# A change to a kernel

A Trainium2 kernel in raw Bass. Each change is traced through the code before it is run; then its result is given, and at the end why.

## The inputs

From the reference program:

~~~python
kernel_name = 'mk_vit_tower_d2_tok_img768_r4_2d0731'
~~~

The reference program's inputs, by name, type and shape:

~~~text
x: float32 [64, 3, 112, 112]
L0_tok_ln1_g: float32 [768]
L0_tok_ln1_b: float32 [768]
L0_tok_W: float32 [768, 192]
L0_tok_b: float32 [192]
L0_tok_ln2_g: float32 [192]
L0_tok_ln2_b: float32 [192]
L0_attn_W_qkv: float32 [192, 576]
L0_attn_b_qkv: float32 [576]
L0_attn_W_proj: float32 [192, 192]
L0_attn_b_proj: float32 [192]
L0_attn_W_gp: float32 [192, 49]
L0_attn_alpha: float32 [1]
L0_ffn_f_know: float32 [128, 192, 128]
L0_ffn_r_know: float32 [128, 128, 192]
L0_ffn_W_fk: float32 [192, 64]
L0_ffn_b_fk: float32 [64]
L0_ffn_W_rk: float32 [192, 64]
L0_ffn_b_rk: float32 [64]
L0_ffn_emb_fk: float32 [128, 64]
L0_ffn_emb_rk: float32 [128, 64]
L1_attn_qkv_w: float32 [576, 192]
L1_attn_qkv_b: float32 [576]
L1_attn_proj_w: float32 [192, 192]
L1_attn_proj_b: float32 [192]
L1_attn_temperature: float32 [1]
L1_ffn_switch_w: float32 [192, 8]
L1_ffn_switch_b: float32 [8]
L1_ffn_w1: float32 [8, 192, 768]
L1_ffn_b1: float32 [8, 768]
L1_ffn_w2: float32 [8, 768, 192]
L1_ffn_b2: float32 [8, 192]
~~~

## The kernel

This version passes the check below. Parts that the changes do not touch are left out, as marked.

~~~python
import itertools
import math
from contextlib import ExitStack
import concourse.bass as bass
from concourse import mybir
ALU = mybir.AluOpType
ACT = mybir.ActivationFunctionType
AX = mybir.AxisListType
F32 = mybir.dt.float32
I32 = mybir.dt.int32
U32 = mybir.dt.uint32
BF16 = mybir.dt.bfloat16
P = 128
IMAGES = 64
SEQ = 49
TOKENS = IMAGES * SEQ
TILES = -(-TOKENS // P)
PADDED = TILES * P
LAST = TOKENS - (TILES - 1) * P
GROUP = 5
TURNS = TILES // GROUP
D = 192
DH = D // 2
PATCH = 768
PCH = PATCH // P
PAIRS = IMAGES // 2
SLOT = 64
COLS = (IMAGES + 2) * SLOT
EPS = 1e-5
SCALE = float(D) ** -0.5
EXPERTS = 8
HIDDEN = 768
CAPACITY = int(1.25 * TOKENS / EXPERTS)
EXPERT_SLOTS = -(-CAPACITY // P) * P
MOE_SLOTS = EXPERTS * EXPERT_SLOTS
QSTRIDE = SEQ + 32
# ... lines 37 to 42 stand in the diff
WINDOW = P
SLOTS = 4 * TOKENS
SLOT_TILES = SLOTS // P
SLOT_COLS = SLOTS + WINDOW
STEPS = SLOT_TILES + NEURONS - 1
LOADS = 15
W_RING = 10
X_RING = 8
O_RING = 8
class Program:
    def __init__(self, nc, ctx):
        self.nc, self.ctx = nc, ctx
        self.of_stage, self.cleared = [], []
        self.software = {name: [nc.alloc_semaphore(f"{name}{i}") for i in range(n)] for name, n in (
            ("feat_gathered", X_RING), ("feat_sent", O_RING), ("rest_gathered", X_RING), ("rest_sent", O_RING),
            ("moe_sent", 1), ("ex_stored", 2), ("fin_gathered", GROUP))}
    def sb(self, name, shape, dt=F32):
        return self.ctx.enter_context(self.nc.sbuf_tensor(name, shape, dt))
    def bank(self, name):
        return self.ctx.enter_context(self.nc.psum_tensor(name, [P, 512], F32))
    def lasting(self, name):
        return self.nc.alloc_semaphore(name)
    def sem(self, name):
        self.of_stage.append(self.nc.alloc_semaphore(name))
        return self.of_stage[-1]
    def stage(self, build, *args):
        self.of_stage = []
        build(self.nc, self, *args)
        for sem in self.cleared:
            self.nc.release_semaphore(sem)
        nums = sorted(sem.num for sem in self.of_stage)
        for _, run in itertools.groupby(enumerate(nums), lambda at: at[1] - at[0]):
            run = [num for _, num in run]
            self.nc.gpsimd.sem_clear(range(run[0], run[-1] + 1))
        self.cleared = self.of_stage
def row_to_all(dram_row, n, parts=P):
    return dram_row.rearrange("(a n) -> a n", a=1).broadcast_to([parts, n])
def lasting_semaphores(p, m):
    s = m.sems
    for n in ("c_attn0", "c_ffn0", "c_attn1", "c_moe", "c_qkv1", "c_fill_moe", "out_stored"):
        s[n] = p.lasting(n)
def load_patches(sp, m, a):
    s = m.sems
    for g in range(TURNS):
        t0 = g * GROUP
        n = GROUP if g < TURNS - 1 else GROUP - 1
        sp.dma_start(m.x_all[:, t0:t0 + n, :],
# ... lines 90 to 103 left out
def set_constants(pool, m):
# ... lines 105 to 111 left out
    pool.affine_select(out=m.ident[:, :], in_=m.ident[:, :], compare_op=ALU.not_equal, fill=1.0,
                       base=0, pattern=[[-1, P]], channel_multiplier=1).then_inc(s["c_ident"], 1)
def load_later(sp, m, a):
# ... lines 115 to 140 left out
    for dst, src in ((m.w_proj1[:, :, :], half(a["L1_attn_proj_w"])),
                     (m.b_qk1[:, :], a["L1_attn_qkv_b"][:, 0:4]), (m.b_v1[:, :], a["L1_attn_qkv_b"][:, 4:6]),
                     (m.r_bproj1[:, :], row_to_all(a["L1_attn_proj_b"], D)),
                     (m.score_scale[:, :], row_to_all(a["L1_attn_temperature"], 1)),
# ... lines 145 to 147 left out
def clear_expert_slots(sp, m):
    sp.dma_start(m.moe_in[0:MOE_SLOTS, :].rearrange("(t q) d -> q t d", q=P),
                 m.zeros[:, 0:D].unsqueeze(1).broadcast_to([P, MOE_SLOTS // P, D])).then_inc(m.sems["c_fill_moe"], 16)
# ... lines 151 to 163 left out
        ins = dve.bn_stats(bn[:, j, :], m.h[:, tiles(g * GROUP + j), :])
# ... lines 165 to 167 left out
        ins = dve.bn_aggr(m.mv_group[:, j, :], bn[:, j, :])
# ... lines 169 to 205 left out
def front(nc, p, m, a):
# ... lines 207 to 230 left out
    with nc.Block() as block:
# ... lines 232 to 237 left out
        def _(dve):
# ... lines 239 to 270 left out
            def centre(g):
                dve.wait_ge(y_step, 2 * g + 2)
                for t in range(g * GROUP, (g + 1) * GROUP):
                    ins = dve.scalar_tensor_tensor(m.h[:, t, :], m.h[:, t, :], m.mv2[:, t, 0:1], m.r_g2[:, :], ALU.subtract,
# ... lines 275 to 364 left out
        def _(pe):
# ... lines 366 to 383 left out
            for columns, bank, done in ((m.g1, m.bank[6], means_ready), (m.b1, m.bank[7], bias_ready)):
                for c in range(PCH):
                    mm = pe.matmul(bank[:, 0:D], columns[:, c:c + 1].broadcast_to([P, P]), m.w_tok[:, c, :],
# ... lines 387 to 403 left out
class LayerNorm:
# ... lines 405 to 413 left out
    def rows(self, dve, g):
        m = self.m
        dve.wait_ge(self.rstd_step, 2 * g + 2)
        for j in range(GROUP):
            now = tiles(g * GROUP + j)
            dve.tensor_scalar(one(m.xn[:, now, :]), one(m.h[:, now, :]), one(m.mv[:, now, 0:1]), m.rstd[:, now],
                              ALU.subtract, ALU.mult).then_inc(self.xn_ready, 1)
# ... lines 421 to 447 left out
class Projection:
    PER = 8
    N = PER * SEQ
    def __init__(self, p, m, name, w, bias, loaded, lifted):
        self.m, self.w, self.bias, self.loaded, self.lifted = m, w, bias, loaded, lifted
# ... lines 453 to 473 left out
    def take(self, act, g):
# ... lines 475 to 477 left out
        for c in self.turns(g):
            at = QSTRIDE - SEQ + c * self.PER * QSTRIDE
            for o in range(4):
# ... lines 481 to 486 left out
                act.activation(out, got, ACT.Identity, bias=self.bias[:, o:o + 1]).then_inc(self.out, 1)
class GroupProjection:
    PER = 8
    N = PER * SEQ
    def __init__(self, p, m, lifted, banks):
        self.m, self.lifted, self.banks = m, lifted, banks
        self.ready, self.out, self.scaled = [p.sem("qk0_" + n) for n in ("ready", "out", "scaled")]
# ... lines 494 to 498 left out
    def scale_bias(self, pool):
        m = self.m
        pool.wait_ge(m.sems["c_attn0"], m.n_attn0)
        pool.tensor_scalar(m.b_qk0[:, 2:4], m.b_qk0[:, 2:4], SCALE, None, ALU.mult).then_inc(self.scaled, 1)
    def spread(self, act, c):
        m = self.m
        for h in range(2):
            act.activation(m.kg[:, c, h, :, SEQ:2 * SEQ], m.w_gp[:, h, :].unsqueeze(1).broadcast_to([DH, self.PER, SEQ]), ACT.Copy)
# ... lines 507 to 518 left out
    def take(self, act, c, o):
        m = self.m
        if c == 0 and o == 0:
            act.wait_ge(self.scaled, 1)
# ... lines 523 to 525 left out
        if o < 2:
            act.activation(m.qd[:, c, o, :], got, ACT.Identity, bias=m.b_qk0[:, o:o + 1]).then_inc(self.out, 1)
        else:
            act.activation(m.kg[:, c, o - 2, :, 0:SEQ], got.rearrange("q (i k) -> q i k", k=SEQ),
                           ACT.Identity, bias=m.b_qk0[:, o:o + 1], scale=SCALE).then_inc(self.out, 1)
def group_attention(nc, p, m):
    s = m.sems
    (scores_ready, peaks, lowered, exp_ready, sums, inverses, probs_ready, v_ready, v_out, groups_turned, groups_out,
     group_ready, mixed, weights_ready, weights_turned, weights_out, heads_ready, heads_out, gate, cleared) = [
        p.sem("a0_" + n) for n in (
            "scores_ready", "peaks", "lowered", "exp_ready", "sums", "inverses", "probs_ready", "v_ready", "v_out",
            "groups_turned", "groups_out", "group_ready", "mixed", "weights_ready", "weights_turned", "weights_out",
            "heads_ready", "heads_out", "gate", "cleared")]
    STEPS = IMAGES // 8
    W = 2 * SEQ
    with ExitStack() as mem:
        sb = lambda n, shape: mem.enter_context(nc.sbuf_tensor("a0_" + n, shape, F32))
        at = [2 * PADDED + 4 * IMAGES * SEQ]
        def area(*shape):
            n = math.prod(shape)
            at[0] += n
            assert at[0] <= 6 * COLS
            return m.arena[:, at[0] - n:at[0]].rearrange(
                "q (a b c) -> q a b c", a=shape[0], b=shape[1]) if len(shape) == 3 else m.arena[:, at[0] - n:at[0]]
# ... lines 550 to 559 left out
        total = sb("total", [P, 8])
        inverse = sb("inverse", [P, 8])
# ... lines 562 to 564 left out
        with nc.Block() as block:
# ... lines 566 to 569 left out
            def _(pe):
# ... lines 571 to 573 left out
                def scores(g):
                    if g:
                        pe.wait_ge(lowered, g)
# ... lines 577 to 583 left out
                    mm.then_inc(scores_ready, 1)
                def values(g):
                    for u in range(4):
# ... lines 587 to 594 left out
                        if u % 2:
                            mm.then_inc(v_ready, 1)
# ... lines 597 to 623 left out
                def heads(g):
                    pe.wait_ge(weights_out, g + 1)
                    if g:
                        pe.wait_ge(heads_out, 2 * g)
                    for k in range(2):
                        for c in range(2):
                            for b in range(2):
                                for half in range(2):
                                    q = slice(half * SLOT, half * SLOT + SEQ)
                                    at = k * P + b * SLOT
                                    to = (c * 4 + 2 * k + b) * SEQ
                                    mm = pe.matmul(O[half][0:DH, to:to + SEQ], v[q, g % 2, 2 * k + b, c * DH:(c + 1) * DH],
                                                   weights_t[q, at:at + SEQ], start=True, stop=True)
                    mm.then_inc(heads_ready, 1)
                pe.wait_ge(s["c_attn0"], m.n_attn0)
                for g in range(STEPS):
# ... lines 640 to 644 left out
                    if g:
                        heads(g - 1)
                    products(g)
                turn_weights(STEPS - 1)
                heads(STEPS - 1)
            @block.gpsimd
            def _(pool):
                pool.memset(group[:, :, :, :], 0.0).then_inc(cleared, 1)
                pool.memset(weights[:, :, :, :], 0.0).then_inc(cleared, 1)
            @block.vector
            def _(dve):
# ... lines 656 to 662 left out
                dve.wait_ge(cleared, 2)
                every = lambda x: x[:, :].unsqueeze(2).broadcast_to([P, 8, SEQ])
                merged = lambda x: x[:, :, :, :].rearrange("q p k c -> q (p k) c")
                def shifted(g):
                    dve.wait_ge(scores_ready, g + 1)
                    dve.reduce_max(peak[:, :], scores_of, AX.X).then_inc(peaks, 1)
                    dve.wait_ge(peaks, g + 1)
                    if g:
                        dve.wait_ge(exp_ready, g)
                    dve.tensor_tensor(merged(low), scores_of, every(peak), ALU.subtract).then_inc(lowered, 1)
                def take_values(g, u):
                    dve.wait_ge(v_ready, 2 * g + u + 1)
                    if g >= 2:
                        dve.wait_ge(heads_ready, g - 1)
                    dve.tensor_tensor(v[:, g % 2, 2 * u:2 * u + 2, :],
                                      V[u][:, 0:2 * D].rearrange("q (u d) -> q u d", u=2),
                                      m.r_bv0[:, :].unsqueeze(1).broadcast_to([P, 2, D]), ALU.add).then_inc(v_out, 1)
                def normalise(g):
                    dve.wait_ge(exp_ready, g + 1)
                    dve.reduce_sum(total[:, :], merged(e), AX.X).then_inc(sums, 1)
                    dve.wait_ge(sums, g + 1)
                    dve.reciprocal(inverse[:, :], total[:, :]).then_inc(inverses, 1)
                    dve.wait_ge(inverses, g + 1)
                    of = inverse[:, :].rearrange("q (p k) -> q p k", k=2)
                    if g >= 2:
                        dve.wait_ge(groups_turned, g - 1)
                    for k, to in ((1, group), (0, probs)):
                        dve.tensor_tensor(to[:, g % 2, :, 0:SEQ], e[:, :, k, :],
                                          of[:, :, k:k + 1].broadcast_to([P, 4, SEQ]), ALU.mult).then_inc(probs_ready, 1)
# ... lines 692 to 712 left out
            def _(act):
                act.wait_ge(s["c_attn0"], m.n_attn0)
                act.activation(a_col[:, 0:1], m.alpha[:, :], ACT.Exp, scale=-1.0).then_inc(gate, 1)
# ... lines 716 to 720 left out
                def exps(g):
                    act.wait_ge(lowered, g + 1)
                    if g:
                        act.wait_ge(probs_ready, 2 * g)
                    act.activation(e[:, :, :, :], low[:, :, :, :], ACT.Exp).then_inc(exp_ready, 1)
# ... lines 726 to 730 left out
                def lift_heads(g):
                    act.wait_ge(heads_ready, g + 1)
                    images = m.at[:, :, 8 * g * SEQ:8 * (g + 1) * SEQ].rearrange("q c (k h b) -> q c k h b", k=2, h=2)
                    for half in range(2):
                        for c in range(2):
                            ins = act.activation(
                                images[:, c, :, half, :],
                                O[half][0:DH, c * 4 * SEQ:(c + 1) * 4 * SEQ].rearrange("q (k b) -> q k b", k=2), ACT.Copy)
                        ins.then_inc(heads_out, 1)
                for g in range(STEPS):
                    if g:
                        lift_weights(g - 1)
                    exps(g)
                    lift_groups(g)
                    if g:
                        lift_heads(g - 1)
                lift_weights(STEPS - 1)
                lift_heads(STEPS - 1)
def output_projection(nc, p, m, name, heads, w, r_bias, w_next=None):
# ... lines 750 to 752 left out
    with nc.Block() as block:
        @block.tensor
        def _(pe):
            def project(g):
                for t in range(g * GROUP, (g + 1) * GROUP):
                    if t >= GROUP:
                        pe.wait_ge(added, t - GROUP + 1)
                    for h in range(2):
                        mm = pe.matmul(m.bank[t % GROUP][:, 0:D], heads[:, h, t * P:(t + 1) * P], w[:, h, :],
# ... lines 762 to 778 left out
        def _(pool):
            with pool.Fori(0, TURNS) as g:
                rows = m.h[:, tiles(g * GROUP, GROUP), :]
                pool.tensor_tensor(rows, rows, r_bias[:, :].unsqueeze(1).broadcast_to([P, GROUP, D]), ALU.add)\
# ... lines 783 to 804 left out
def route(nc, p, m):
    (z_ready, z_out, logits_ready, top, index, shifted, exp_done, mark, four_set, hot, hot_turned, hot_out, less, e4, dsum,
     denom, inverse, passed) = [p.sem("route_" + n) for n in (
         "z_ready", "z_out", "logits_ready", "top", "index", "shifted", "exp_done", "mark", "four_set", "hot",
         "hot_turned", "hot_out", "less", "e4", "dsum", "denom", "inverse", "passed")]
    N = PADDED // 8
    stored = p.sem("route_stored")
    with ExitStack() as mem:
# ... lines 813 to 817 left out
        total = sb("total", [P, TILES, 2])
# ... lines 819 to 823 left out
        with nc.Block() as block:
# ... lines 825 to 856 left out
            def _(act):
                with act.Fori(0, 4) as c:
                    for b in range(2):
                        act.wait_ge(z_ready, 2 * c + b + 1)
                        act.activation(zt[:, bass.ds((2 * c + b) * N, N)], m.bank[b][:, 0:N], ACT.Identity,
                                       bias=m.b_route[:, :]).then_inc(z_out, 1)
                def tile(g, b):
                    t = 2 * g + b
                    for r in range(2):
                        act.wait_ge(shifted, t + 1)
                        act.wait_ge(exp_done, 4 * g)
                        act.activation(scratch[:, b, r, :], m.bank[2 * b + r][:, 0:P], ACT.Exp,
                                       bias=one(shift[:, tiles(t), r:r + 1]),
                                       accum_out=one(total[:, tiles(t), r:r + 1])).then_inc(exp_done, 1)
# ... lines 871 to 876 left out
                act.activation(m.w4[:, :, :, :], m.w4[:, :, :, :], ACT.Exp).then_inc(e4, 1)
            @block.vector
            def _(dve):
                dve.memset(four[:, :, :, :], LOWEST).then_inc(four_set, 1)
                dve.wait_ge(four_set, 1)
                def tile(g, b):
# ... lines 883 to 892 left out
                    dve.tensor_tensor(m.w4[:, tiles(t), :, :].rearrange("q a r k -> q (a r) k"), top8[:, b, :, 0:4],
                                      top8[:, b, :, 0:1].broadcast_to([P, 2, 4]), ALU.subtract).then_inc(less, 1)
# ... lines 895 to 909 left out
                dve.reduce_sum(sum4[:, :, :], m.w4[:, :, :, :], AX.X).then_inc(dsum, 1)
                dve.wait_ge(dsum, 1)
                dve.scalar_tensor_tensor(sum4[:, :, :], total[:, :, :], 1e-8, sum4[:, :, :], ALU.mult,
                                         ALU.add).then_inc(denom, 1)
                dve.wait_ge(denom, 1)
                dve.reciprocal(sum4[:, :, :], sum4[:, :, :]).then_inc(inverse, 1)
                dve.wait_ge(inverse, 1)
                dve.tensor_tensor(m.w4[:, :, :, :], m.w4[:, :, :, :],
                                  sum4[:, :, :].unsqueeze(3).broadcast_to([P, TILES, 2, 4]), ALU.mult)
class ProjectionBias:
    def __init__(self, p, m):
        self.m = m
        self.ready, self.scaled = [p.sem("pb_" + n) for n in ("ready", "scaled")]
    def product(self, pe):
        m = self.m
        pe.wait_ge(m.sems["c_attn1"], m.n_attn1)
        for h in range(2):
            mm = pe.matmul(m.bank[7][:, 0:D], m.b_v1[:, h:h + 1].broadcast_to([DH, P]), m.w_proj1[:, h, :],
                           start=(h == 0), stop=(h == 1))
        mm.then_inc(self.ready, 1)
    def add(self, dve):
        m = self.m
        dve.wait_ge(m.sems["c_attn1"], m.n_attn1)
        dve.tensor_scalar(m.score_scale[:, :], m.score_scale[:, :], 0.01, None, ALU.max).then_inc(self.scaled, 1)
        dve.wait_ge(self.scaled, 1)
        dve.reciprocal(m.score_scale[:, :], m.score_scale[:, :]).then_inc(self.scaled, 1)
        dve.wait_ge(self.scaled, 2)
        dve.tensor_scalar(m.score_scale[:, :], m.score_scale[:, :], float(HEAD) ** -0.5, None, ALU.mult)
        dve.wait_ge(self.ready, 1)
        dve.tensor_tensor(m.r_bproj1[:, :], m.r_bproj1[:, :], m.bank[7][:, 0:D], ALU.add)
class SlotOrder:
    GROUPS = TILES // GROUP
    BANKS = (2, 3, 4, 5, 6)
    def __init__(self, p, m, r, area, sb):
        self.m, self.r = m, r
        (self.cleared, self.counted, self.step, self.incl_ready, self.masked, self.turned, self.zmax, self.split,
         self.hot, self.placed, self.table_read, self.begun_ready, self.steps_ready, self.stepped, self.listed, self.spread, self.before_ready,
         self.found) = [
            p.sem(f"order{r}_" + n) for n in (
                "cleared", "counted", "step", "incl_ready", "masked", "turned", "zmax", "split", "hot", "placed",
# ... lines 950 to 956 left out
        self.before = area(2 * P).rearrange("q (a n) -> q a n", a=2)
# ... lines 958 to 965 left out
    def vector(self, dve):
# ... lines 967 to 984 left out
        dve.scalar_tensor_tensor(self.before[:, 1, :], m.bank[7][:, P:2 * P], need[:, 1:2], self.before[:, 0, :], ALU.is_lt,
# ... lines 986 to 988 left out
        then(dve.tensor_tensor(off[:, :], incl[:, 1:2], need[:, 1:2], ALU.subtract))
        dve.scalar_tensor_tensor(cum[:, 0:TOKENS], cum[:, 0:TOKENS], off[:, :], chosen[:, 0:TOKENS], ALU.add,
                                 ALU.mult).then_inc(self.masked, 1)
# ... lines 992 to 1020 left out
        then(dve.tensor_tensor(self.first[:, :], incl[:, 0:1], need[:, 0:1], ALU.subtract))
        dve.scalar_tensor_tensor(m.neuron[:, 3:4], need[:, 0:1], float(WINDOW), need[:, 1:2], ALU.mult, ALU.subtract)
        dve.tensor_scalar(self.begun[:, 0, :], m.iota[:, 0:STEPS], self.first[:, :], None, ALU.is_ge)
        dve.tensor_scalar(self.begun[:, 1, :], m.iota[:, 0:STEPS], incl[:, 0:1], None, ALU.is_ge).then_inc(self.begun_ready, 1)
# ... lines 1025 to 1029 left out
    def count(self, pe):
        m = self.m
        pe.wait_ge(self.counted, 1)
        pe.transpose(m.bank[7][:, P:2 * P], self.need[:, 1:2].broadcast_to([P, P]), m.ident[:, :]).then_inc(self.spread, 1)
        pe.wait_ge(self.before_ready, 1)
        pe.matmul(m.bank[7][:, 0:2], self.before[:, 1, :], self.need[:, :], start=True, stop=True).then_inc(self.incl_ready, 1)
        pe.wait_ge(self.masked, 1)
# ... lines 1037 to 1065 left out
def neuron_order_weights(dve, m, area, then):
# ... lines 1067 to 1072 left out
    then(dve.tensor_tensor(pairs4[:, :, :, :], idx.unsqueeze(2).broadcast_to(G4), idx_at.unsqueeze(3).broadcast_to(G4),
                           ALU.is_equal))
    then(dve.tensor_tensor(pairs4[:, :, :, :], pairs4[:, :, :, :], w.unsqueeze(2).broadcast_to(G4), ALU.mult))
    then(dve.reduce_sum(w_new[:, :, :], pairs4[:, :, :, :], AX.X))
# ... lines 1077 to 1097 left out
        _, values = self.nc.values_load_multi_w_load_instructions(
            self.m.steps[kind:kind + 1, self.r, i * LOADS:(i + 1) * LOADS], engines=[engine], min_val=0, max_val=limit,
            skip_runtime_bounds_check_because="SlotOrder clips owners and beginnings")
# ... lines 1101 to 1194 left out
def neuron_layers(nc, p, m, a):
    at = [TILES * D]
    def area(n):
        at[0] += n
        assert at[0] <= SLOT_COLS
        return m.tail[:, at[0] - n:at[0]]
    m.index_at = area(TILES * 8).rearrange("q (t r k) -> q t r k", r=2, k=4)
    bias = ProjectionBias(p, m)
    cleared, reordered = p.sem("feat_cleared"), p.sem("feat_reordered")
    with ExitStack() as mem:
# ... lines 1205 to 1211 left out
        with nc.Block() as block:
# ... lines 1213 to 1227 left out
            def _(dve):
                order[0].vector(dve)
                dve.memset(m.wide[:, :, SLOTS:SLOT_COLS], 0.0).then_inc(cleared, 1)
# ... lines 1231 to 1237 left out
                bias.add(dve)
                windows.place(dve, None)
                sums.add(dve)
                dve.memset(m.tail[:, SLOTS:SLOT_COLS], 0.0).then_inc(cleared, 1)
                restore.place(dve, None)
            @block.tensor
            def _(pe):
# ... lines 1245 to 1247 left out
                pe.wait_ge(cleared, 1)
                done = 0
                for t in range(SLOT_TILES):
# ... lines 1251 to 1253 left out
                    if t == 2 * (TILES + GROUP):
                        order[1].list_steps(pe)
                        pe.wait_ge(order[1].stepped, 1)
                        bias.product(pe)
# ... lines 1258 to 1261 left out
                pe.wait_ge(cleared, 2)
# ... lines 1263 to 1286 left out
def weighted_sum(dve, m, out, rows, t, r, step, before, summed, add):
    for k in range(4):
# ... lines 1289 to 1296 left out
        else:
            ins.then_inc(summed, 1)
class FeatureSums:
    def __init__(self, p, m, sent):
        self.m, self.sent = m, sent
        self.loaded = [p.sem(f"sums_loaded{g}") for g in range(TURNS)]
        self.weighted, self.halved, self.summed, self.stored = [p.sem("sums_" + n) for n in (
            "weighted", "halved", "summed", "stored")]
# ... lines 1305 to 1311 left out
    def add(self, dve):
        m = self.m
        for g in range(TURNS):
            dve.wait_ge(self.loaded[g], 16 if g < TURNS - 1 else 48)
            rows = self.rows[:, g * GROUP:(g + 1) * GROUP, :, :]
            w = m.w4[:, tiles(g * GROUP, GROUP), 0, :].unsqueeze(3).broadcast_to([P, GROUP, 4, NEURONS])
# ... lines 1318 to 1321 left out
            dve.tensor_tensor(m.hidden[:, g * GROUP:(g + 1) * GROUP, :], rows[:, :, 0, :], rows[:, :, 1, :], ALU.add)\
                .then_inc(self.summed, 1)
    def store(self, sp):
        m = self.m
        for g in range(TURNS):
            sp.wait_ge(self.summed, g + 1)
            sp.dma_start(m.hidden_rows[g * GROUP * P:(g + 1) * GROUP * P, :].rearrange("(t q) d -> q t d", q=P),
                         m.hidden[:, g * GROUP:(g + 1) * GROUP, :]).then_inc(self.stored, 16)
def combine_restored(nc, p, m, a):
    loaded = [p.sem(f"comb1_loaded{j}") for j in range(GROUP)]
    step, summed, part, aggregated, stats, passed = [p.sem("comb1_" + n) for n in (
        "step", "summed", "part", "aggregated", "stats", "passed")]
# ... lines 1334 to 1336 left out
    with nc.Block() as block:
        def load(eng, t):
            if t >= GROUP:
                eng.wait_ge(summed, t - GROUP + 1)
            load_parts(eng, m.rk_parts, rows[:, t % GROUP:t % GROUP + 1, :], t, 1, loaded[t % GROUP])
        @block.sync
        def _(sp):
            for t in range(TILES):
                load(sp, t)
                if t == GROUP:
                    sp.dma_start(m.w_qkv1[:, :, :], a["L1_attn_qkv_w"].rearrange("(h q) n -> q h n", h=2))\
                        .then_inc(m.sems["c_qkv1"], 16)
        @block.gpsimd
        def _(pool):
            for g in range(TURNS):
                ln.rstd(pool, g)
        @block.vector
        def _(dve):
            def group(g):
                for j in range(GROUP):
                    t = g * GROUP + j
                    dve.wait_ge(loaded[j], 16 * g + 16 if t < TILES - 1 else 16 * g + 32)
                    weighted_sum(dve, m, m.h[:, t, :], rows[:, j, :].rearrange("q (k n) -> q k n", k=4), t, 1, step, 3 * t,
                                 summed, True)
                row_statistics(dve, m, m.mv, g, (summed, g * GROUP + GROUP), part, aggregated, stats, passed)
            qk.clear_gaps(dve)
            for g in range(TURNS):
                group(g)
                if g:
                    ln.rows(dve, g - 1)
            ln.rows(dve, TURNS - 1)
        @block.tensor
        def _(pe):
            for g in range(TURNS):
                ln.turn(pe, g)
                qk.project(pe, g)
        @block.scalar
        def _(act):
            for g in range(TURNS):
                ln.lift(act, g)
                qk.take(act, g)
def images_of(t):
    return range(t * P // SEQ, min(IMAGES, -(-(t + 1) * P // SEQ)))
def first_tile(a):
    return a * SEQ // P
def last_tile(a):
    return ((a + 1) * SEQ - 1) // P
class SparseAttention:
    NH, HB = HEADS, HEADS // 2
    KEYS = HB * SEQ
    PART = 32
# ... lines 1388 to 1405 stand in the diff
        self.top_b = by_head(area(NH * 8))
# ... lines 1407 to 1412 stand in the diff
        self.S = [(m.bank[0], m.bank[1]), (m.bank[2], m.bank[3])]
        self.PT, self.V = (m.bank[4], m.bank[5]), (m.bank[6], m.bank[7])
        self.O = m.bank[5][:, 2 * P:4 * P]
    def scores(self, pe, t):
        m, KEYS, PART = self.m, self.KEYS, self.PART
        pe.wait_ge(self.k_blocks, images_of(t)[-1] + 1)
        if t >= 2:
            pe.wait_ge(self.scores_out, t - 1)
        parts = range(-(-(min(TOKENS, (t + 1) * P) - t * P) // PART))
        of = [range((t * P + g * PART) // SEQ, min(IMAGES, -(-(t * P + (g + 1) * PART) // SEQ))) for g in parts]
        for c in range(2):
            for n in range(2):
                for g in parts:
                    if n < len(of[g]):
                        a = of[g][n]
                        at = PART + a * QSTRIDE + t * P + g * PART - a * SEQ
                        mm = pe.matmul(self.S[t % 2][c][g * PART:(g + 1) * PART, 0:KEYS], m.q1[:, c, at:at + PART],
                                       self.kb[:, a % self.K_RING, c, :], start=(n == 0), stop=(n == len(of[g]) - 1))
        mm.then_inc(self.scores_ready, 1)
    def values(self, pe, a):
        m = self.m
        if a >= 2:
            pe.wait_ge(self.v_blocks, a - 1)
        wv = m.w_qkv1[:, :, 2 * D:3 * D]
        for c in range(2):
            for e in range(2):
                mm = pe.matmul(self.V[a % 2][e * SLOT:(e + 1) * SLOT, 0:D], m.xt[:, c, a * SEQ:a * SEQ + SLOT], wv[:, c, :],
                               start=(c == 0), stop=(c == 1))
        mm.then_inc(self.v_ready, 1)
    def turn_probs(self, pe, t):
        pe.wait_ge(self.scaled, t + 1)
        if t:
            pe.wait_ge(self.heads_out, t)
        for j in range(self.HB):
            mm = pe.transpose(self.PT[j // 4][:, (j % 4) * P:(j % 4 + 1) * P],
                              self.kept[t % 2][:, 2 * j:2 * j + 2, :].rearrange("q h k -> q (h k)"), self.m.ident[:, :])
        mm.then_inc(self.probs_turned, 1)
    def heads(self, pe, t):
        PART = self.PART
        pe.wait_ge(self.probs_out, t + 1)
        pe.wait_ge(self.v_blocks, images_of(t)[-1] + 1)
        for a in images_of(t):
            lo, hi = max(0, a * SEQ - t * P), min(P, (a + 1) * SEQ - t * P)
            for c in range(2):
                for jj in range(3):
                    mm = pe.matmul(self.O[jj * PART:(jj + 1) * PART, c * P + lo:c * P + hi],
                                   self.vb[:, a % self.V_RING, 3 * c + jj, :], self.pt[:, 3 * c + jj, lo:hi],
                                   start=True, stop=True)
        mm.then_inc(self.heads_ready, 1)
    def block(self, pool, a):
        m = self.m
        if a >= self.K_RING:
            pool.wait_ge(self.scores_ready, last_tile(a - self.K_RING) + 1)
        for c in range(2):
            ins = pool.tensor_tensor(self.kb[:, a % self.K_RING, c, :].rearrange("q (h k) -> q h k", h=self.HB),
                                     m.k1[:, c, a * SEQ:(a + 1) * SEQ].unsqueeze(1).broadcast_to([DH, self.HB, SEQ]),
                                     m.head_mask[:, :].unsqueeze(2).broadcast_to([DH, self.HB, SEQ]), ALU.mult)
        ins.then_inc(self.k_blocks, 1)
    def clear(self, pool):
        for x in self.kept:
# ... lines 1473 to 1490 stand in the diff
        pool.tensor_tensor(kept, kept, self.total[t % 2].unsqueeze(2).broadcast_to([P, self.NH, SEQ]), ALU.mult)\
            .then_inc(self.scaled, 1)
    def select(self, dve, t):
        u = t % 2
        half = [range(n * self.HB, (n + 1) * self.HB) for n in range(2)]
        def largest(top, x, n, done):
            for h in half[n]:
                ins = dve.max(top[:, h, :], x[:, h, :])
            ins.then_inc(done, 1)
        def without(top, x, n, done):
            for h in half[n]:
                ins = dve.match_replace(self.work[:, h, :], top[:, h, :], x[:, h, :], LOWEST)
# ... lines 1503 to 1509 stand in the diff
            dve.wait_ge(self.top1, 2 * t + n + 1).then_inc(self.passed, 1)
            without(self.top_a[u], self.sc[u], n, self.rest1)
        for n in range(2):
            dve.wait_ge(self.rest1, 2 * t + n + 1).then_inc(self.passed, 1)
            largest(self.top_b, self.work, n, self.top2)
# ... lines 1515 to 1522 stand in the diff
        if t:
# ... lines 1524 to 1539 stand in the diff
        act.activation(m.values, m.zeros[:, 0:1].broadcast_to([P, self.V_RING * self.HB * self.PART]), ACT.Copy)\
            .then_inc(self.v_cleared, 1)
        act.wait_ge(self.v_cleared, 1)
# ... lines 1543 to 1557 stand in the diff
            act.wait_ge(self.heads_ready, last_tile(a - self.V_RING) + 1)
        for e in range(2):
            q = slice(e * SLOT, (e + 1) * SLOT)
            src = self.V[a % 2][q, 0:D].rearrange("q (j e d) -> q j e d", j=self.HB, e=2)
            ins = act.activation(self.vb[q, a % self.V_RING, :, e * HEAD:(e + 1) * HEAD], src[:, :, e, :], ACT.Copy)
        ins.then_inc(self.v_blocks, 1)
    def lift_probs(self, act, t):
        act.wait_ge(self.probs_turned, t + 1)
        act.wait_ge(self.heads_ready, t)
        act.activation(self.pt[:, 0:4, :], self.PT[0][:, :].rearrange("q (j n) -> q j n", j=4), ACT.Copy)
        act.activation(self.pt[:, 4:6, :], self.PT[1][:, 0:2 * P].rearrange("q (j n) -> q j n", j=2), ACT.Copy)\
            .then_inc(self.probs_out, 1)
    def lift_heads(self, act, t):
        n = min(P, TOKENS - t * P)
        act.wait_ge(self.heads_ready, t + 1)
        act.activation(self.m.at1[:, :, t * P:t * P + n],
                       self.O[0:DH, :].rearrange("q (c n) -> q c n", c=2)[:, :, 0:n], ACT.Copy)\
            .then_inc(self.heads_out, 1)
def sparse_attention(nc, p, m):
    at = [0]
    def area(n):
        at[0] += n
        assert at[0] <= TILES * D
        return m.tail[:, at[0] - n:at[0]]
    attend = SparseAttention(p, m, area, m.tail[:, TILES * D + 2 * PADDED:SLOT_COLS])
    new = [[a for a in images_of(t) if first_tile(a) == t] for t in range(TILES)]
    with nc.Block() as block:
# ... lines 1585 to 1634 stand in the diff
             "valued", "back_turned", "counted", "before_ready")
    step, less, exp_ready, spread, turned, rows_out, enough, over_ready, valued, back_turned, \
        counted, before_ready = [p.sem("moe_" + n) for n in names]
    at = [0]
    def area(n):
        at[0] += n
        assert at[0] <= 6 * COLS
        return m.arena[:, at[0] - n:at[0]]
    E = EXPERTS
    C = P // E
    by_expert = lambda x: x.rearrange("q (t e) -> q t e", e=E)
    logits, probs, first = [by_expert(area(TILES * E)) for _ in range(3)]
    equal_all = by_expert(area(2 * C * E))
    equal = equal_all[:, 0:TILES, :]
    halves_q = area(2 * P).rearrange("q (u e c) -> q u e c", u=2, e=E)
    low, total, route = [area(TILES) for _ in range(3)]
    spread_q = area(TILES * P).rearrange("q (t e c) -> q t e c", t=TILES, e=E)
    rows, above_all = [area(PADDED) for _ in range(2)]
    halves, above, level, run = [area(2 * P) for _ in range(4)]
    lo, thr, count, over, room, level_at, part, before = [area(1) for _ in range(8)]
    value_all = area(2 * C)
    value = value_all[:, 0:TILES]
    BANKS = -(-TILES // 4)
    T8 = [P, TILES, E]
    with nc.Block() as block:
        @block.tensor
        def _(pe):
            pe.wait_ge(spread, 1)
            for t in range(TILES):
                mm = pe.transpose(m.bank[t // 4][:, (t % 4) * P:(t % 4 + 1) * P],
                                  spread_q[:, t, :, :].rearrange("q e c -> q (e c)"), m.ident[:, :])
                mm.then_inc(turned, 1)
            pe.wait_ge(rows_out, 1)
            for u in range(2):
                mm = pe.transpose(m.bank[0][:, u * P:(u + 1) * P], halves_q[:, u, :, :].rearrange("q e c -> q (e c)"),
                                  m.ident[:, :])
            mm.then_inc(turned, 1)
            for n in range(ROUNDS):
                pe.wait_ge(enough, n + 1)
                pe.matmul(m.bank[7][:, 0:1], m.group_ones[:, :], over, start=True, stop=True).then_inc(over_ready, 1)
            for n, weights in enumerate((m.group_ones, m.group_before, m.group_before)):
                pe.wait_ge(counted, n + 1)
                pe.matmul(m.bank[7][:, 0:1], weights[:, :], count, start=True, stop=True).then_inc(before_ready, 1)
            pe.wait_ge(valued, 1)
            for u in range(2):
                mm = pe.transpose(m.bank[0][:, u * P:(u + 1) * P], level[:, u * P:(u + 1) * P], m.ident[:, :])
            mm.then_inc(back_turned, 1)
        @block.scalar
        def _(act):
            act.wait_ge(less, 1)
            act.activation(probs, probs, ACT.Exp).then_inc(exp_ready, 1)
# ... lines 1686 to 1692 left out
        def _(dve):
# ... lines 1694 to 1699 left out
            then(dve.tensor_tensor(logits, m.bank[7][:, 0:TILES * E].rearrange("q (t e) -> q t e", e=E),
                                   m.r_switch[:, :].unsqueeze(1).broadcast_to(T8), ALU.add))
            then(dve.reduce_max(low, logits, AX.X))
            dve.tensor_tensor(probs, logits, low.unsqueeze(2).broadcast_to(T8), ALU.subtract).then_inc(less, 1)
            dve.wait_ge(exp_ready, 1)
            then(dve.reduce_sum(total, probs, AX.X))
            then(dve.reciprocal(total, total))
            then(dve.tensor_tensor(probs, probs, total.unsqueeze(2).broadcast_to(T8), ALU.mult))
            then(dve.reduce_max(m.prob_max[:, :], probs, AX.X))
            best = m.prob_max[:, :].unsqueeze(2).broadcast_to(T8)
            expert = m.iota[:, 0:E].unsqueeze(1).broadcast_to(T8)
            then(dve.tensor_tensor(equal, probs, best, ALU.is_lt))
            dve.memset(equal_all[:, TILES:2 * C, :], 0.0)
            then(dve.scalar_tensor_tensor(first, equal, float(E), expert, ALU.mult, ALU.add))
            then(dve.tensor_reduce(route, first, AX.X, ALU.min))
            then(dve.tensor_tensor(equal, expert, route.unsqueeze(2).broadcast_to(T8), ALU.is_equal))
# ... lines 1716 to 1718 left out
            dve.tensor_copy(spread_q.rearrange("q t e c -> q (t e) c"), equal.rearrange("q t e -> q (t e)").unsqueeze(2).broadcast_to([P, TILES * E, C]))\
# ... lines 1720 to 1724 left out
            for r in range(ROUNDS):
                width /= C
                then(dve.scalar_tensor_tensor(thr, m.threshold[:, 0:1], width, lo, ALU.mult, ALU.add))
                then(dve.tensor_scalar(above_all[:, now], rows[:, now], thr, None, ALU.is_ge, ALU.add, accum_out=count))
                dve.tensor_scalar(over, count, float(CAPACITY), None, ALU.is_ge).then_inc(enough, 1)
# ... lines 1730 to 1733 left out
            then(dve.tensor_tensor(level_at, lo, level_at, ALU.subtract))
            dve.tensor_scalar(above, halves, lo, None, ALU.is_gt, ALU.add, accum_out=count).then_inc(counted, 1)
            dve.wait_ge(before_ready, 1)
            then(dve.tensor_scalar(room, m.bank[7][:, 0:1], -1.0, float(CAPACITY), ALU.mult, ALU.add))
            dve.tensor_scalar(level, halves, level_at, None, ALU.is_equal, ALU.add, accum_out=count).then_inc(counted, 1)
# ... lines 1739 to 1741 left out
            then(dve.tensor_tensor(room, room, m.bank[7][:, 0:1], ALU.subtract))
            then(dve.scalar_tensor_tensor(level, run, room, level, ALU.is_le, ALU.mult))
            then(dve.tensor_tensor(above, above, level, ALU.add))
            dve.reduce_sum(count, above, AX.X).then_inc(counted, 1)
# ... lines 1746 to 1750 left out
            then(dve.reduce_max(value_all.rearrange("q (c u) -> q u c", u=2),
                                m.bank[0][:, 0:2 * P].rearrange("q (u e c) -> q u c e", u=2, e=E), AX.X))
# ... lines 1753 to 1759 left out
            dve.tensor_tensor(m.scale_out[:, :], m.prob_max[:, :], m.scale_xn[:, :], ALU.subtract)
# ... lines 1761 to 1770 left out
def experts(nc, p, m, a):
# ... lines 1772 to 1778 left out
    def area(parts, n):
        at[0] += n
        assert at[0] <= 6 * COLS
        return m.arena[0:parts, at[0] - n:at[0]]
# ... lines 1783 to 1796 left out
    with nc.Block() as block:
# ... lines 1798 to 1864 left out
        def _(act):
            with act.Fori(0, EXPERTS // 2) as g:
                for u in range(2):
                    e = 2 * g + u
                    act.wait_ge(o_ready, ST * e)
                    for f in range(FC):
                        act.wait_ge(h_ready, FC * e + f + 1)
                        act.activation(hid[:, f, :], m.bank[2 + f % 2][:, :], ACT.Gelu,
                                       bias=m.b_up[:, bass.ds(e, 1), f]).then_inc(h_out, 1)
# ... lines 1874 to 1938 left out
def build(nc, a, out):
    with ExitStack() as ctx:
# ... lines 1941 to 2000 left out
        m.score_scale = p.sb("score_scale", [P, 1])
# ... lines 2002 to 2086 left out
~~~

## The check

Each version is built for the chip and then run in the instruction-level simulator with its race detector on. The run must end, and the outputs must be finite and agree with the reference within bounds. A version can fail by a data race, a semaphore race, a deadlock, NaN or inf, wrong values, a read of memory that it has not written, or a refusal by the build. The simulator fills memory that was never written with NaN and refuses most reads of bytes that still belong to an earlier tile. The race detector takes semaphore waits and drains, with what follows from them, as order. Queue order serves between TensorE's matmuls and transposes, except in the row-tile case below; on another engine it does not order a compute instruction's write after an earlier compute instruction's read, whatever the distance. It also counts as data races, when nothing orders them, two engines on one PSUM bank and 32-partition quadrant, reads included; two matmuls from different row tiles of one tiling mode into one bank and quadrant; and two Pool instructions in which different Q7 cores both read or both write the same 16 partitions, the cores being counted from each operand's start partition. A wait on an engine's compute instruction covers its earlier compute instructions. Most reads of SBUF or PSUM bytes last written under another tensor's name are refused, padding included.

## Change 1, to the kernel above

~~~diff
--- before.py
+++ after.py
@@ -37,6 +37,7 @@
 ROUNDS = 7
 HEADS = 12
 HEAD = D // HEADS
+DROPPED = -1e36
 LOWEST, HIGHEST = -3.0e38, 3.0e38
 R2 = 64
 NEURONS = 128
@@ -1388,18 +1389,18 @@
     K_RING, V_RING = 4, 7
     def __init__(self, p, m, area, after_xn):
         self.m = m
-        names = ("k_blocks", "scores_ready", "scores_out", "top1", "rest1", "top2", "rest2", "top3", "lowered", "exp_ready",
-                 "masked", "kept_ready", "summed", "inverse", "scaled", "cleared", "v_ready", "v_cleared", "v_blocks",
+        names = ("k_blocks", "scores_ready", "scores_out", "top1", "rest1", "top2", "rest2", "top3", "offset", "filled", "exp_ready",
+                 "masked", "inverse", "scaled", "cleared", "v_ready", "v_cleared", "v_blocks",
                  "probs_turned", "probs_out", "heads_ready", "heads_out", "passed")
         (self.k_blocks, self.scores_ready, self.scores_out, self.top1, self.rest1, self.top2, self.rest2, self.top3,
-         self.lowered, self.exp_ready, self.masked, self.kept_ready, self.summed, self.inverse, self.scaled, self.cleared,
+         self.offset, self.filled, self.exp_ready, self.masked, self.inverse, self.scaled, self.cleared,
          self.v_ready, self.v_cleared, self.v_blocks, self.probs_turned, self.probs_out, self.heads_ready, self.heads_out,
          self.passed) = [
             p.sem("a1_" + n) for n in names]
         NH, HB, KEYS = self.NH, self.HB, self.KEYS
         by_head = lambda x: x.rearrange("q (h k) -> q h k", h=NH)
         self.work = by_head(area(NH * SEQ))
-        self.ex = [by_head(area(NH * SEQ)) for _ in range(2)]
+        self.filled_sc = [by_head(area(NH * SEQ)) for _ in range(2)]
         self.sc = [by_head(area(NH * SEQ)) for _ in range(2)]
         self.mask = [by_head(area(NH * SEQ // 2).bitcast(BF16)) for _ in range(2)]
         self.top_a = [by_head(area(NH * 8)) for _ in range(2)]
@@ -1407,6 +1408,7 @@
         self.top_c = by_head(area(NH * 8))
         self.kept = [by_head(after_xn[:, 0:NH * SLOT]), by_head(area(NH * SLOT))]
         self.total = [area(NH) for _ in range(2)]
+        self.least = [area(NH) for _ in range(2)]
         self.pt = m.spare[:, 0:HB * P].rearrange("q (j n) -> q j n", j=HB)
         self.kb = m.ring[0:DH, 12 * D:12 * D + 2 * self.K_RING * KEYS].rearrange("q (u c n) -> q u c n", u=self.K_RING, c=2)
         self.vb = m.values.rearrange("q (u j c) -> q u j c", u=self.V_RING, j=HB)
@@ -1473,18 +1475,20 @@
             pool.memset(x[:, :, SEQ:SLOT], 0.0).then_inc(self.cleared, 1)
         pool.memset(self.m.at1[:, :, TOKENS:PADDED], 0.0).then_inc(self.cleared, 1)
         pool.wait_ge(self.cleared, 3)
-    def lower(self, pool, t):
+    def offsets(self, pool, t):
+        u, m = t % 2, self.m
         pool.wait_ge(self.top1, 2 * t + 2)
         if t >= 2:
-            pool.wait_ge(self.kept_ready, t - 1)
-        pool.tensor_tensor(self.ex[t % 2], self.sc[t % 2], self.top_a[t % 2][:, :, 0:1].broadcast_to([P, self.NH, SEQ]),
-                           ALU.subtract).then_inc(self.lowered, 1)
-    def keep(self, pool, t):
-        pool.wait_ge(self.exp_ready, t + 1)
+            pool.wait_ge(self.exp_ready, t - 1)
+        pool.tensor_scalar(self.least[u], self.top_a[u][:, :, 0], m.score_scale[:, 0:1], -1.0, ALU.mult, ALU.mult)\
+            .then_inc(self.offset, 1)
+    def fill(self, pool, t):
+        u = t % 2
         pool.wait_ge(self.masked, t + 1)
         if t >= 2:
-            pool.wait_ge(self.probs_turned, t - 1)
-        pool.tensor_tensor(self.kept[t % 2][:, :, 0:SEQ], self.ex[t % 2], self.mask[t % 2], ALU.mult).then_inc(self.kept_ready, 1)
+            pool.wait_ge(self.exp_ready, t - 1)
+        pool.scalar_tensor_tensor(self.filled_sc[u], self.mask[u], DROPPED, self.sc[u], ALU.mult, ALU.add)\
+            .then_inc(self.filled, 1)
     def scale(self, pool, t):
         kept = self.kept[t % 2][:, :, 0:SEQ]
         pool.wait_ge(self.inverse, t + 1)
@@ -1503,7 +1507,7 @@
             ins.then_inc(done, 1)
         dve.wait_ge(self.scores_out, t + 1).then_inc(self.passed, 1)
         if t >= 2:
-            dve.wait_ge(self.lowered, t - 1)
+            dve.wait_ge(self.offset, t - 1)
         for n in range(2):
             largest(self.top_a[u], self.sc[u], n, self.top1)
         for n in range(2):
@@ -1515,8 +1519,6 @@
         for n in range(2):
             dve.wait_ge(self.top2, 2 * t + n + 1).then_inc(self.passed, 1)
             without(self.top_b, self.work, n, self.rest2)
-        if t:
-            self.sum(dve, t - 1)
         for n in range(2):
             dve.wait_ge(self.rest2, 2 * t + n + 1).then_inc(self.passed, 1)
             largest(self.top_c, self.work, n, self.top3)
@@ -1524,16 +1526,11 @@
             self.invert(dve, t - 1)
         dve.wait_ge(self.top3, 2 * t + 2)
         if t >= 2:
-            dve.wait_ge(self.kept_ready, t - 1)
-        dve.tensor_tensor(self.mask[u], self.sc[u], self.top_c[:, :, 7:8].broadcast_to([P, self.NH, SEQ]), ALU.is_ge)\
+            dve.wait_ge(self.filled, t - 1)
+        dve.tensor_tensor(self.mask[u], self.sc[u], self.top_c[:, :, 7:8].broadcast_to([P, self.NH, SEQ]), ALU.is_lt)\
             .then_inc(self.masked, 1)
-    def sum(self, dve, t):
-        dve.wait_ge(self.kept_ready, t + 1)
-        if t >= 2:
-            dve.wait_ge(self.scaled, t - 1)
-        dve.reduce_sum(self.total[t % 2], self.kept[t % 2][:, :, 0:SEQ], AX.X).then_inc(self.summed, 1)
     def invert(self, dve, t):
-        dve.wait_ge(self.summed, t + 1)
+        dve.wait_ge(self.exp_ready, t + 1)
         dve.reciprocal(self.total[t % 2], self.total[t % 2]).then_inc(self.inverse, 1)
     def set_values(self, act):
         m = self.m
@@ -1543,15 +1540,22 @@
     def lift_scores(self, act, t):
         act.wait_ge(self.scores_ready, t + 1)
         if t >= 2:
-            act.wait_ge(self.masked, t - 1)
-            act.wait_ge(self.lowered, t - 1)
+            act.wait_ge(self.filled, t - 1)
         for c in range(2):
             ins = act.activation(self.sc[t % 2][:, c * self.HB:(c + 1) * self.HB, :],
                                  self.S[t % 2][c][:, 0:self.KEYS].rearrange("q (h k) -> q h k", h=self.HB), ACT.Copy)
         ins.then_inc(self.scores_out, 1)
     def exps(self, act, t):
-        act.wait_ge(self.lowered, t + 1)
-        act.activation(self.ex[t % 2], self.ex[t % 2], ACT.Exp, scale=self.m.score_scale[:, 0:1]).then_inc(self.exp_ready, 1)
+        u = t % 2
+        act.wait_ge(self.filled, t + 1)
+        act.wait_ge(self.offset, t + 1)
+        if t >= 2:
+            act.wait_ge(self.probs_turned, t - 1)
+        for h in range(self.NH):
+            ins = act.activation(self.kept[u][:, h, 0:SEQ], self.filled_sc[u][:, h, :], ACT.Exp,
+                                 bias=self.least[u][:, h:h + 1], scale=self.m.score_scale[:, 0:1],
+                                 accum_out=self.total[u][:, h:h + 1])
+        ins.then_inc(self.exp_ready, 1)
     def spread_values(self, act, a):
         act.wait_ge(self.v_ready, a + 1)
         if a >= self.V_RING:
@@ -1585,50 +1589,52 @@
         @block.tensor
         def _(pe):
             attend.scores(pe, 0)
-            for t in range(TILES + 1):
+            for t in range(TILES + 2):
                 if t + 1 < TILES:
                     attend.scores(pe, t + 1)
                 if t < TILES:
                     for a in new[t]:
                         attend.values(pe, a)
-                if t:
-                    attend.turn_probs(pe, t - 1)
-                    attend.heads(pe, t - 1)
+                if t >= 2:
+                    attend.turn_probs(pe, t - 2)
+                    attend.heads(pe, t - 2)
         @block.gpsimd
         def _(pool):
             for a in new[0]:
                 attend.block(pool, a)
             attend.clear(pool)
+            for a in new[1]:
+                attend.block(pool, a)
             for t in range(TILES + 1):
-                if t + 1 < TILES:
-                    for a in new[t + 1]:
+                if t:
+                    attend.fill(pool, t - 1)
+                if t < TILES:
+                    attend.offsets(pool, t)
+                if t + 2 < TILES:
+                    for a in new[t + 2]:
                         attend.block(pool, a)
-                if t:
-                    attend.keep(pool, t - 1)
-                if t < TILES:
-                    attend.lower(pool, t)
                 if t:
                     attend.scale(pool, t - 1)
         @block.vector
         def _(dve):
             for t in range(TILES):
                 attend.select(dve, t)
-            attend.sum(dve, TILES - 1)
             attend.invert(dve, TILES - 1)
         @block.scalar
         def _(act):
             attend.set_values(act)
             attend.lift_scores(act, 0)
-            for t in range(TILES + 1):
+            for t in range(TILES + 2):
+                if 1 <= t <= TILES:
+                    attend.exps(act, t - 1)
+                if t + 1 < TILES:
+                    attend.lift_scores(act, t + 1)
                 if t < TILES:
-                    attend.exps(act, t)
-                    if t + 1 < TILES:
-                        attend.lift_scores(act, t + 1)
                     for a in new[t]:
                         attend.spread_values(act, a)
-                if t:
-                    attend.lift_probs(act, t - 1)
-                    attend.lift_heads(act, t - 1)
+                if t >= 2:
+                    attend.lift_probs(act, t - 2)
+                    attend.lift_heads(act, t - 2)
 def route_experts(nc, p, m):
     s = m.sems
     names = ("step", "less", "exp_ready", "spread", "turned", "rows_out", "enough", "over_ready",
~~~

### Trace

1. The hunks in order.
 - Constants: `DROPPED = -1e36` is new.
 - `__init__`: semaphores `lowered`, `kept_ready`, `summed` go; `offset`, `filled` come. `ex` is replaced by `filled_sc` of the same size, and `least` (two of NH columns) is new.
 - Pool: `lower` and `keep` become `offsets` and `fill`, which touch `least`, `top_a`, `mask`, `sc`, `filled_sc`.
 - DVE `select`: waits move to `offset` and `filled`, the mask compare flips to `is_lt`, `sum` goes, and `invert` waits on `exp_ready`.
 - Act: `lift_scores` waits on `filled`; `exps` writes `kept` and `total` by head.
 - Block bodies: PE and Act loops run to TILES + 2, with `turn_probs`, `heads`, `lift_probs`, `lift_heads` at t - 2. Pool builds K blocks one tile further ahead.

2. Space. NH = 12, SEQ = 49, so NH * SEQ = 588. In `area`: work 588, filled_sc 1176, sc 1176, mask 2 * 294 = 588, top_a 192, top_b 96, top_c 96, one kept 768, total 24, least 24. The sum is 4728 columns against `assert at[0] <= TILES * D` = 25 * 192 = 4800. It fits.

3. New Pool operands. `least[u]` is [P, 12] and `top_a[u][:, :, 0]` is [P, 12] with step 8, all in SBUF. `scalar_tensor_tensor` on Pool takes a BF16 mask and F32 scores, both SBUF. The Trainium skill forbids Pool only PSUM operands and does not say whether this form is accepted. No refusal follows from the printed lines.

4. Values. The mask is 1 where a score is below the 24th largest. `mask * -1e36 + sc` stays finite in fp32. Then exp(scale * x - scale * max) is 0 for a dropped key, and `accum_out` adds the kept ones. The largest key contributes about 1, so the sum is nonzero. With the bias -max * scale this is the old softmax. The arithmetic is sound.

5. Does anything overwrite `total` or `kept` while the tile two before still uses them? `exps(t)` waits `probs_turned >= t - 1`. That count comes from `turn_probs(t-2)`, which waited `scaled >= t - 1`, the Pool instruction that read `total` and rewrote `kept`. Ordered. `kept` columns 49 to 63 are written by `clear` only, and PE reads them after `scaled`, a later Pool instruction. Closed.

6. Can `least`, `filled_sc`, `sc` or `mask` be rewritten early?
 - `offsets(t)` and `fill(t)` wait `exp_ready >= t - 1`, after the last read by `exps(t-2)`.
 - `lift_scores(t)` waits `filled >= t - 1`. `fill(t-2)` waited `masked >= t - 1`, which follows the DVE reads of `sc`.
 - The mask for t waits `filled >= t - 1`.
 - `top_a` waits `offset >= t - 1`.

 All four have a wait, including the removed `lowered` and `kept_ready` uses.

7. The K ring with the longer lead. New images by tile: `first_tile(a) = a * 49 // 128` gives new[0] = 0, 1, 2; new[1] = 3, 4, 5; new[2] = 6, 7 (294 // 128 = 2, 343 // 128 = 2); new[3] = 8, 9, 10.
 - Pool's `block(4)` and `block(5)` come before the loop and wait `scores_ready >= 1`. `scores(0)` needs only `k_blocks >= 3`, which new[0] supplies.
 - At Pool t = 0, blocks 6 and 7 wait `scores_ready >= 2`. `scores(1)` needs `k_blocks >= 6`, already issued.

 The start does not stall.

8. First trips of Act.
 - Before the loop: `lift_scores(0)`.
 - t = 0: `lift_scores(1)`, then spread 0, 1, 2.
 - t = 1: `exps(0)`, needing `filled >= 1` from Pool t = 1, which follows `masked >= 1`. Then `lift_scores(2)`, needing `filled >= 1` and `scores_ready >= 3`, then spread 3, 4, 5.
 - `scores(2)` sits at PE t = 1 with `k_blocks >= 8`, met by Pool t = 0.

 These advance.

9. Act t = 2. `exps(1)` needs `filled >= 2`, made at Pool t = 2. Before it, Pool t = 1 ran `offsets(1)`, then blocks 8, 9, 10, whose wait is at most last_tile(6) + 1 = 342 // 128 + 1 = 3, met by `scores(2)`. Then `scale(0)` needs `inverse >= 1`. DVE gives it inside `select(1)` after `exp_ready >= 1`, which `exps(0)` raised. `lift_scores(3)` needs `scores_ready >= 4` from PE t = 2: `k_blocks >= images_of(3)[-1] + 1 = 11` and `scores_out >= 2`, both met. So Act reaches the spread loop.

10. Does the V ring survive the delay of the heads by one tile? Act t = 2 runs `for a in new[t]` with 6, then 7. V_RING is 7, so `if a >= self.V_RING` holds for a = 7 and the next line is `act.wait_ge(self.heads_ready, last_tile(a - self.V_RING) + 1)`. last_tile(0) = 48 // 128 = 0, so the wait is for `heads_ready >= 1`.

11. Who raises `heads_ready` to 1? Only `heads(0)`. PE now runs it at t = 2, where it starts with `pe.wait_ge(self.probs_out, t + 1)`, that is `probs_out >= 1`. `probs_out` is raised only by `lift_probs(0)` on Act. In the new Act loop `if t >= 2: attend.lift_probs(act, t - 2)` first fires at t = 2, and it is written after the spread loop. Act therefore holds at image 7's wait with `lift_probs(0)` behind it. The Trainium skill calls the ScalarE queue strict FIFO, so the later instruction cannot pass.

12. Could PE escape otherwise? At t = 2 it issues `scores(3)`, `values(6)`, `values(7)` (waits `v_blocks >= 5` and 6, both supplied), then `turn_probs(0)` (`scaled >= 1`, met), then stands at `probs_out >= 1`. `heads_ready` stays 0 and `probs_out` stays 0. In the old order `lift_probs(0)` and `heads(0)` ran at t = 1, before image 7 was spread. The cycle is new with this change.

13. PSUM along the way. `turn_probs` still waits `heads_out` before rewriting banks 4 and 5, and S and V banks keep their `scores_out` and `v_blocks` waits. No collision appears in the steps before the stop.

14. Weighing. Buffer reuse, space and values close. The Act and PE wait on each other at image 7 is certain on every schedule and comes early, in trip t = 2. The only uncertain item ahead of it is the build's acceptance of the Pool `scalar_tensor_tensor`, on which nothing printed speaks. The forecast is a hang in sparse attention.

Verdict before the run: it deadlocks (chance of passing: 3 in 100).

### Result

The version was refused by the build.

~~~text
ValueError: I-24816: Engine Pool is invalid for TensorScalarPtr instruction. Must be DVE. A scalar_tensor_tensor runs only on the Vector engine (DVE), and the compiler refuses the program. Use nc.vector.scalar_tensor_tensor
  line 71, in stage: build(self.nc, self, *args)
  line 1601, in sparse_attention: @block.gpsimd
  line 1610, in _: attend.fill(pool, t - 1)
  line 1490, in fill: pool.scalar_tensor_tensor(self.filled_sc[u], self.mask[u], DROPPED, self.sc[u], ALU.mult, ALU.add)\
~~~

## Trying a fix

The message refuses `pool.scalar_tensor_tensor` in `fill`: that form runs only on the Vector engine. The change introduced it when `fill` replaced `keep`. Step 3 let it through. The refusal came at `fill(0)`, after `offsets(0)` had been built, so the Pool `tensor_scalar` form stands. A repair can split the product and the sum into two Pool instructions with a completion wait between them; moving the work to DVE would give up the Pool role. The build stopped before the deadlock of steps 10 to 12. Moving Act's lifts ahead of the spreads is not enough: for new[3] = 8, 9, 10, `values(10)` waits `v_blocks >= 9`, while `turn_probs(1)` stands behind it. PE must therefore turn probabilities and multiply heads before `values` too.

~~~diff
--- before.py
+++ after.py
@@ -1391,8 +1391,8 @@
         self.m = m
         names = ("k_blocks", "scores_ready", "scores_out", "top1", "rest1", "top2", "rest2", "top3", "offset", "filled", "exp_ready",
-                 "masked", "inverse", "scaled", "cleared", "v_ready", "v_cleared", "v_blocks",
+                 "masked", "dropped", "inverse", "scaled", "cleared", "v_ready", "v_cleared", "v_blocks",
                  "probs_turned", "probs_out", "heads_ready", "heads_out", "passed")
         (self.k_blocks, self.scores_ready, self.scores_out, self.top1, self.rest1, self.top2, self.rest2, self.top3,
-         self.offset, self.filled, self.exp_ready, self.masked, self.inverse, self.scaled, self.cleared,
+         self.offset, self.filled, self.exp_ready, self.masked, self.dropped, self.inverse, self.scaled, self.cleared,
          self.v_ready, self.v_cleared, self.v_blocks, self.probs_turned, self.probs_out, self.heads_ready, self.heads_out,
          self.passed) = [
@@ -1488,6 +1488,7 @@
         if t >= 2:
             pool.wait_ge(self.exp_ready, t - 1)
-        pool.scalar_tensor_tensor(self.filled_sc[u], self.mask[u], DROPPED, self.sc[u], ALU.mult, ALU.add)\
-            .then_inc(self.filled, 1)
+        pool.tensor_scalar(self.filled_sc[u], self.mask[u], DROPPED, None, ALU.mult).then_inc(self.dropped, 1)
+        pool.wait_ge(self.dropped, t + 1)
+        pool.tensor_tensor(self.filled_sc[u], self.filled_sc[u], self.sc[u], ALU.add).then_inc(self.filled, 1)
     def scale(self, pool, t):
         kept = self.kept[t % 2][:, :, 0:SEQ]
@@ -1593,10 +1594,10 @@
                 if t + 1 < TILES:
                     attend.scores(pe, t + 1)
+                if t >= 2:
+                    attend.turn_probs(pe, t - 2)
+                    attend.heads(pe, t - 2)
                 if t < TILES:
                     for a in new[t]:
                         attend.values(pe, a)
-                if t >= 2:
-                    attend.turn_probs(pe, t - 2)
-                    attend.heads(pe, t - 2)
         @block.gpsimd
         def _(pool):
@@ -1630,10 +1631,10 @@
                 if t + 1 < TILES:
                     attend.lift_scores(act, t + 1)
+                if t >= 2:
+                    attend.lift_probs(act, t - 2)
+                    attend.lift_heads(act, t - 2)
                 if t < TILES:
                     for a in new[t]:
                         attend.spread_values(act, a)
-                if t >= 2:
-                    attend.lift_probs(act, t - 2)
-                    attend.lift_heads(act, t - 2)
 def route_experts(nc, p, m):
     s = m.sems
~~~

The split uses Pool forms already built, and `dropped` orders its in-place sum. One semaphore is added, which brings the stage back to its count before the change; the space stays at 4728. For any image of `new[t]`, `last_tile(a - 7)` is at most t - 2, so the ring wait needs only `heads(t - 2)`, now ahead of the spread on PE and Act. K blocks need at most `scores(t + 1)`. What remains uncertain is mainly the per-head `accum_out` and the Pool pointer scalar. Chance of passing: 84 in 100.

The patched version passed the check.

The run confirms the split and the reorderings together: the build accepts the split and the program ends with right outputs. It was not run on a chip. No run tested the split or the two reorderings alone. The patch cures both faults. It gives up the one-instruction fill and lets neither `values` nor the spreads of a trip run ahead of that trip's heads. `fill` could instead sit on DVE, at more work there.

## Why change 1 failed

The rule comes from the builder: a `scalar_tensor_tensor` belongs to DVE, wherever its operands lie. Before the change Pool had none in these lines; `lower` and `keep` each used a `tensor_tensor`.

The rule of the hidden fault: a wait for a ring slot must not stand, on its queue, ahead of an instruction that its own release needs. The old loops kept this by lifting and multiplying tile t - 1 in trip t, before the next trip's images were spread.

The trace in hindsight. Step 3 went wrong. It checked that the operands lie in SBUF, left the form's acceptance open, and still closed with "No refusal follows from the printed lines". Every printed `scalar_tensor_tensor` of the passing kernel is issued by `dve`, while Pool uses `tensor_tensor`, `tensor_scalar`, `memset` and `affine_select`. That pattern was a warning, though not a proof; the builder's rule decides. Step 14 named the build's acceptance as uncertain and still ranked the hang above it, although a refusal comes before any run.

The wait cycle of steps 10 to 12 holds by the code. No run reached it, since the build stopped first and the patched version reordered both queues.

Step 4 skipped a smaller point: adding a finite score to -1e36 gives -1e36 in fp32, which is harmless.

To carry over. When a change puts an instruction form on an engine where the kernel has never issued it, check that the engine accepts that form, apart from where the operands lie, before tracing waits; here Pool took `tensor_scalar` and `tensor_tensor` but not `scalar_tensor_tensor`.
